# A change to a kernel

A Trainium2 kernel in raw Bass. Each change is traced through the code before it is run; then its result is given, and at the end why.

## The kernel

This version passes the check below. Parts that the changes do not touch are left out, as marked.

~~~python
import concourse.bass as bass
from concourse import mybir
from contextlib import ExitStack
def gnn_kernel(nc, a, out, stop_after=9):
    f32, bf16 = mybir.dt.float32, mybir.dt.bfloat16
    i32, u32, i16, u16 = mybir.dt.int32, mybir.dt.uint32, mybir.dt.int16, mybir.dt.uint16
    ALU, ACT, AX = mybir.AluOpType, mybir.ActivationFunctionType, mybir.AxisListType
    ds = bass.ds
    P = 128
    N, D = a["x"].shape
    E = a["src"].shape[0]
    NB = -(-N // P)
# ... lines 13 to 18 left out
    RW = D + H
    G = 8
    HALVES = 2
    TILES = -(-E // P)
    STEPS = -(-(TILES + NB - 1) // (G * HALVES)) * G * HALVES
    TILES = STEPS - NB + 1
    GROUPS = STEPS // G
    ROWS = TILES * P
    EP = 125
    EC = E // EP
    assert EP * EC == E and EC % (2 * G) == 0
    CH = -(-TILES // P)
    NO_KEY = 20000
# ... lines 32 to 38 left out
    list_d = [dram(f"edge_list{l}", [ROWS, 2], i32) for l in range(2)]
# ... lines 40 to 42 left out
    with ctx:
        def sb(name, shape, dt):
            return ctx.enter_context(nc.sbuf_tensor(name, shape, dt))
        def sem(name):
            return ctx.enter_context(nc.semaphore(name))
        X = sb("X", [P, NB, D], f32)
        TAB = sb("TAB", [P, NB, RW], f32)
        ACC = sb("ACC", [P, NB, RW], f32)
        U = sb("U", [P, 2, NB * RW], f32)
# ... lines 52 to 56 left out
        onehot = sb("onehot", [P, HALVES, G, P], f32)
        far = onehot[:, :, :, :].rearrange("p h g d -> p h (g d)").bitcast(bf16)
        ohT = sb("ohT", [P, G, P], bf16)
        other = [sb(f"other{l}", [P, STEPS], u16) for l in range(2)]
        rel_key = [sb(f"rel_key{l}", [P, STEPS + G], i16) for l in range(2)]
        block_of = [sb(f"block_of{l}", [1, STEPS + G], i32) for l in range(2)]
        idx_slot = sb("idx_slot", [P, HALVES, G], u32)
        rec_slot = sb("rec_slot", [EP, HALVES, G, 2], i32)
        first_tile = [sb(f"first_tile{l}", [1, NB], i32) for l in range(2)]
        dinv = sb("dinv", [P, NB], f32)
        stat = sb("stat", [P, 4, NB], f32)
        deg = sb("deg", [P, NB], f32)
# ... lines 69 to 72 left out
        T2s = U[:, 1, 0:NB * SPLIT * H].bitcast(bf16).rearrange("p (b s t) -> p b s t", s=SPLIT, t=2 * H)
        spread = U[:, 0, 0:G * H * P].rearrange("p (k h d) -> p k h d", h=H, d=P)
# ... lines 75 to 77 left out
        small = sb("small", [P, HALVES, G, H], f32)
        small2 = sb("small2", [P, HALVES, G, H], f32)
        tmax = sb("tmax", [P, G, H], f32)
        iota_row = sb("iota_row", [P, P], f32)
        ident = sb("ident", [P, P], f32)
        below = sb("below", [P, P], f32)
        ones = sb("ones", [P, P], f32)
        pad_rec = sb("pad_rec", [(ROWS - E) // 8, 8, 2], i32)
# ... lines 86 to 91 stand in the diff
        whh = sb("whh", [P, 3 * D], f32)
        vec_names = ["L0_gnn_b", "L1_gnn_b", "L2_gnn_b_in", "L2_gnn_b_out", "L3_gnn_b1", "L3_gnn_g1", "L3_gnn_beta1",
                     "L3_gnn_b2", "L3_gnn_g2", "L3_gnn_beta2", "L3_gnn_a1_src", "L3_gnn_a1_dst", "L3_gnn_a2_src",
                     "L3_gnn_a2_dst"]
# ... lines 96 to 102 left out
        stage, stageT = (onehot[:, :, :, :].rearrange("p h g d -> p (h g d)")[:, t * MG * D:(t + 1) * MG * D]
# ... lines 104 to 107 left out
        nn = sb("nn", [P, D], f32)
        gt = sb("gt", [P, D], f32)
        bn = ohT[:, :, :].rearrange("p g d -> p (g d)").bitcast(f32).rearrange("p (g d) -> p g d", d=P)
        PS = ctx.enter_context(nc.psum_tensor("PS", [P, 8, 512], f32))
# ... lines 112 to 118 stand in the diff
                     "weighted", "dve_chain", "var_ready", "sd_ready", "mm_src_ready", "stage_ready", "tr_done",
                     "stageT_ready", "mm_ready", "mm_used", "table_ready", "table_stored", "gru_src", "gru_stage",
                     "gru_tr", "gru_T", "gru_a", "gru_a2", "gru_a2T", "gru_aT", "gru_gates", "gru_rz", "gru_pre",
                     "gru_n", "gru_used", "bn_src", "bn_sum", "elu_src", "elu_exp", "self_logit", "self_w", "out_ready",
# ... lines 123 to 125 left out
        def need(eng, name, value):
            if not (isinstance(value, int) and value <= 0):
                eng.wait_ge(s[name], value)
        def pairs(eng, body, groups=GROUPS, peel_last=False):
            last = groups - HALVES if peel_last else groups
            for h in range(HALVES):
                body(h, h)
            with eng.Fori(HALVES, last - 1, HALVES) as g0:
                for h in range(HALVES):
                    body(g0 + h, h)
            for g in range(last, groups):
                body(g, g % HALVES)
# ... lines 138 to 154 left out
        ACCf = ACC[:, :, :].rearrange("p b f -> p (b f)")
        TABf = TAB[:, :, :].rearrange("p b f -> p (b f)")
        PSf = PS[:, :, :].rearrange("p b f -> p (b f)")
        src_i = ACCf[0:EP, 0:EC].bitcast(i32)
        dst_i = ACCf[0:EP, EC:2 * EC].bitcast(i32)
        key_block = ACCf[0:EP, 2 * EC:3 * EC]
        mask, scan, prod, pos = (U[0:EP, 0, t * EC:(t + 1) * EC] for t in range(4))
        rec = [TABf[0:EP, 2 * EC * l:2 * EC * (l + 1)].bitcast(i32).rearrange("p (j x) -> p j x", x=2) for l in range(2)]
        place = [onehot[0:EP, :, :, :].rearrange("p h g d -> p (h g d)")[:, 0:EC].bitcast(i32),
# ... lines 164 to 173 stand in the diff
            return PS[:, 6, 2 * H * SPLIT * k:2 * H * SPLIT * (k + 1)]
        @block.sync
        def _(sp):
# ... lines 177 to 182 stand in the diff
                sp.dma_start(vec[:, n, :], flat.partition_broadcast(P)).then_inc(s["vec_loaded"], 16)
            for n, name in enumerate(W_names):
                sp.dma_start(Wt[:, n, :], a[name]).then_inc(s["w_loaded"], 16)
            sp.dma_start(wih[:, :, :], a["L2_gnn_w_ih"].rearrange("(t p) n -> p t n", p=P)).then_inc(s["w_loaded"], 16)
            sp.dma_start(whh[:, :], a["L2_gnn_w_hh"]).then_inc(s["w_loaded"], 16)
            sp.dma_start(gru_b[:, 0, :], a["L2_gnn_b_ih"].rearrange("(o n) -> o n", o=1)).then_inc(s["w_loaded"], 16)
            sp.dma_start(gru_b[:, 1, :], a["L2_gnn_b_hh"].rearrange("(o n) -> o n", o=1)).then_inc(s["w_loaded"], 16)
            sp.wait_ge(s["pad_ready"], 3)
            sp.dma_start(X[:, 0:NB - 1, :], a["x"][0:(NB - 1) * P, :].rearrange("(b p) f -> p b f", p=P))\
              .then_inc(s["x_loaded"], 16)
            sp.dma_start(X[0:TAIL, NB - 1, :], a["x"][(NB - 1) * P:N, :]).then_inc(s["x_loaded"], 16)
            for l in range(2):
# ... lines 195 to 201 stand in the diff
                sp.dma_start(chunk[:, 0:CH - 1, :],
                             list_d[l][0:full, :].rearrange("(c q e) x -> q c (e x)", q=P, e=P))\
                  .then_inc(s["chunk_loaded"], 16)
                sp.dma_start(chunk[0:TILES - (CH - 1) * P, CH - 1, :],
                             list_d[l][full:ROWS, :].rearrange("(q e) x -> q (e x)", e=P))\
                  .then_inc(s["chunk_loaded"], 16)
            def spill_at(g):
                return spill_d[g] if isinstance(g, int) else spill_d[ds(g, 1), :, :].rearrange("g p r -> (g p) r")
            for n, (kind, l, t) in enumerate(PASSES):
                if t is not None and l == 0:
                    sp.wait_ge(s["table_ready"], t + 1)
                    sp.dma_start(table_d[t].rearrange("(b p) f -> p b f", p=P), TAB[:, :, :])\
                      .then_inc(s["table_stored"], 16)
                if kind == "max":
                    def store(g, h):
                        sp.wait_ge(landed_sem(n, h), landed(n, g, h))
# ... lines 218 to 220 left out
                if kind == "att":
                    for h in range(HALVES):
                        sp.wait_ge(s[f"spilled{h}"], 8 * max_base[n])
# ... lines 224 to 228 left out
            sp.wait_ge(s["w_loaded"], 16 * (len(W_names) + 4))
            sp.wait_ge(s["out_ready"], 1)
            sp.dma_start(out[0:(NB - 1) * P, :].rearrange("(b p) f -> p b f", p=P), X[:, 0:NB - 1, :])\
              .then_inc(s["out_stored"], 16)
            sp.dma_start(out[(NB - 1) * P:N, :], X[0:TAIL, NB - 1, :]).then_inc(s["out_stored"], 16)
            sp.wait_ge(s["out_stored"], 32)
        @block.gpsimd
        def _(pool):
            g_ = nc.gpsimd
            g_.memset(X[:, NB - 1, :], 0.0).then_inc(s["pad_ready"], 1)
            g_.memset(pad_rec[:, :, 0:1], NO_KEY).then_inc(s["pad_ready"], 1)
            g_.memset(pad_rec[:, :, 1:2], 0).then_inc(s["pad_ready"], 1)
            g_.iota(iota_row[:, :], pattern=[[1, P]], base=0, channel_multiplier=0,
                    allow_small_or_imprecise_dtypes=True).then_inc(s["const_ready"], 1)
            g_.memset(ones[:, :], 1.0).then_inc(s["const_ready"], 1)
            g_.memset(ident[:, :], 0.0).then_inc(s["const_ready"], 1)
            g_.memset(below[:, :], 0.0).then_inc(s["const_ready"], 1)
            pool.wait_ge(s["const_ready"], 4)
            g_.affine_select(out=ident[:, :], in_=ident[:, :], compare_op=ALU.not_equal, fill=1.0, base=0,
# ... lines 248 to 263 stand in the diff
                            out=list_d[l][:, :], out_offset=bass.IndirectOffsetOnAxis(ap=idx_slot[0:EP, h, k:k + 1], axis=0),
# ... lines 265 to 272 stand in the diff
                        pool.wait_ge(s["weights"], g + (att_base[n] + 1))
                        feats = rows[:, h, :, 0:D].rearrange("p g (h f) -> p g h f", f=FH)
                        g_.tensor_tensor(feats, feats, rows[:, h, :, D:RW].unsqueeze(3).broadcast_to([P, G, H, FH]),
                                         ALU.mult).then_inc(s["weighted"], 1)
                    pairs(pool, weigh)
                if t is None:
                    continue
                if n == FIRST_MAX:
                    for h in range(HALVES):
# ... lines 282 to 284 left out
                def gather(g, h, n=n, kind=kind, l=l, t=t):
                    if not (isinstance(g, int) and g + landed_base(n) < HALVES):
                        pool.wait_ge(landed_sem(n, h), (g - h) * (16 * G // 2) + 16 * G * (landed_base(n) // 2))
                        pool.sem_inc(s["pool_turn"])
                    g_.tensor_copy(idx_slot[:, h, :], other[l][:, ds(g * G, G)]).then_inc(s["idx_copied"], 1)
                    pool.wait_ge(s["idx_copied"], g + (gather_base[n] + 1))
                    pool.sem_inc(s["pool_turn"])
                    pool.wait_ge(s["groups_done"], g + (n * GROUPS - 1))
                    pool.sem_inc(s["pool_turn"])
                    if kind == "max" and not (isinstance(g, int) and g + max_base[n] < HALVES):
                        pool.wait_ge(s[f"spilled{h}"], (g - h) * 8 + 8 * max_base[n])
                        pool.sem_inc(s["pool_turn"])
# ... lines 297 to 302 left out
        def _(act):
# ... lines 304 to 310 left out
            def dense_copies(src):
# ... lines 312 to 314 left out
                with act.Fori(0, NMG, 1) as g:
                    c_.activation(stage[:, :, :], src[:, ds(g * MG, MG), 0:D], ACT.Copy).then_inc(s["stage_ready"], 1)
# ... lines 317 to 332 left out
            with act.Fori(0, NB, 1) as b:
                c_.activation(stage[:, 0, :], TAB[:, ds(b, 1), 0:D], ACT.Copy).then_inc(s["gru_stage"], 1)
                c_.activation(stage[:, 1, :], ACC[:, ds(b, 1), 0:D], ACT.Copy).then_inc(s["gru_stage"], 1)
                c_.activation(stage[:, 2, :], ACC2[:, ds(b, 1), 0:D], ACT.Copy).then_inc(s["gru_stage"], 1)
# ... lines 337 to 351 left out
            for j, n in enumerate(atts):
                dense_copies(UA)
                def spread_heads(g, h):
                    mb = max_base[n - 1]
                    act.wait_ge(s["onehot_ready"], g + ((n - 1) * GROUPS + 1))
                    act.wait_ge(landed_sem(n - 1, h), landed(n - 1, g, h))
                    for k in range(G):
                        if not (isinstance(g, int) and g + mb < 1):
                            act.wait_ge(s["max_ready"], g * G + ((mb - 1) * G + k + 1))
                        for hd in range(H - k % 2):
                            last = c_.activation(spread[:, k, hd, :], far[:, h, k * P:(k + 1) * P], ACT.Identity,
                                                 scale=FAR, bias=rows[:, h, k, D + hd:D + hd + 1])
                        last.then_inc(s["act_spread"], 1)
                pairs(act, spread_heads)
                def turn(g):
# ... lines 367 to 369 left out
                    c_.activation(ohT[:, :, :].rearrange("p k e -> p (k e)"), PSf[:, 6 * 512:6 * 512 + G * P], ACT.Copy)\
                      .then_inc(s["turn_copied"], 1)
                turn(0)
                def att(g, h):
                    act.wait_ge(s["logits"], g + (att_base[n] + 1))
                    c_.activation(rows[:, h, :, D:RW], small[:, h, :, :], ACT.Exp).then_inc(s["weights"], 1)
                    if not (isinstance(g, int) and g + 1 >= GROUPS):
                        turn(g + 1)
                pairs(act, att, peel_last=True)
# ... lines 379 to 381 left out
                act.wait_ge(s["elu_src"], j + 1)
                c_.activation(UB, UB, ACT.Exp).then_inc(s["elu_exp"], 1)
        @block.tensor
# ... lines 385 to 392 stand in the diff
            def turn_tables(l):
                for x in range(2):
                    pe.wait_ge(s["chunk_split"], 4 * l + 2 * x + 2)
                    for c in range(CH):
                        n = min(P, TILES - c * P)
                        last = t_.transpose(PSf[:, c * P:c * P + n], split[0:n, c, :], ident[0:n, 0:n])
                    last.then_inc(s["chunk_turned"], 1)
            mms = [0]
            def dense(weight):
# ... lines 402 to 405 left out
                with pe.Fori(0, NMG, 1) as g:
                    pe.wait_ge(s["stage_ready"], g + (NMG * n + 1))
                    for k in range(MG):
                        last = t_.transpose(PSf[:, k * P:(k + 1) * P], stage[:, k, :], ident[:, :])
                    last.then_inc(s["tr_done"], 1)
                    pe.wait_ge(s["stageT_ready"], g + (NMG * n + 1))
                    pe.wait_ge(s["mm_used"], g + (NMG * n + 1))
                    for k in range(MG):
                        last = t_.matmul(PSf[:, 1024 + k * P:1024 + (k + 1) * P], stageT[:, k, :], weight,
                                         start=True, stop=True)
                    last.then_inc(s["mm_ready"], 1)
            def psum_free(n, g):
                need(pe, "sums_used", n * GROUPS if isinstance(g, int) and g < HALVES else g + (n * GROUPS - 1))
            def sum_pass(n, kind, l):
                def body(g, h):
                    pe.wait_ge(s["onehot_ready"], g + (n * GROUPS + 1))
                    if kind == "agg":
                        pe.wait_ge(landed_sem(n, h), landed(n, g, h))
                    psum_free(n, g)
                    for k in range(G):
# ... lines 426 to 432 stand in the diff
            def max_pass(n):
                mb = max_base[n]
                def body(g, h):
                    if isinstance(g, int) and g == 0:
                        psum_free(n, g)
                    for k in range(G):
                        pe.wait_ge(s["act_spread"], g * G + (mb * G + k + 1))
                        if k % 2:
                            pe.wait_ge(s["dve_spread"], g * (G // 2) + (mb * (G // 2) + k // 2 + 1))
                        if not (isinstance(g, int) and g + mb < 1):
                            pe.wait_ge(s["max_used"], g * G + ((mb - 1) * G + k + 1))
                        for hd in range(H):
                            last = t_.transpose(PS[:, k, hd * P:(hd + 1) * P], spread[:, k, hd, :], ident[:, :])
                        last.then_inc(s["max_ready"], 1)
                    pe.wait_ge(s["max_ready"], g * G + (mb + 1) * G)
                    pe.sem_inc(s["groups_done"])
                pairs(pe, body)
            def att_pass(n):
                regs = [pe.alloc_register(f"pe_block{k}_{n}") for k in range(G)]
                def expand(g, h):
                    if isinstance(g, int) and g == 0:
                        psum_free(n, 0)
                    pe.wait_ge(s["onehot_ready"], g + (n * GROUPS + 1))
                    if not (isinstance(g, int) and g + att_base[n] < 1):
                        pe.wait_ge(s["logits"], g + att_base[n])
                    for k in range(G):
                        last = t_.transpose(PSf[:, 6 * 512 + k * P:6 * 512 + (k + 1) * P], onehot[:, h, k, :],
                                            ident[:, :])
                    last.then_inc(s["turned"], 1)
# ... lines 462 to 464 left out
                    for k in range(G):
                        last = t_.matmul(exp_slot(k), ohT[:, k, :], T2s[:, ds(blocks[k], 1), :, :].rearrange("p b s t -> p (b s t)"),
                                         start=True, stop=True)
                    last.then_inc(s["expanded"], 1)
                pe.wait_ge(s["t2_ready"], att_base[n] // GROUPS + 1)
                expand(0, 0)
                def body(g, h):
                    if not (isinstance(g, int) and g + 1 >= GROUPS):
                        expand(g + 1, 1 - h)
                    pe.wait_ge(s["weighted"], g + (att_base[n] + 1))
                    psum_free(n, g)
                    for k in range(G):
                        last = t_.matmul(agg_slot(h, k), onehot[:, h, k, :], rows[:, h, k, 0:RW], start=True, stop=True)
                    last.then_inc(s["groups_done"], 1)
# ... lines 479 to 502 left out
            with pe.Fori(0, NB, 1) as b:
                pe.wait_ge(s["gru_stage"], b * 3 + 3)
                for k in range(3):
                    last = t_.transpose(PS[:, 0, k * P:(k + 1) * P], stage[:, k, :], ident[:, :])
                last.then_inc(s["gru_tr"], 1)
# ... lines 508 to 512 left out
                for k in range(2):
                    last = t_.transpose(PS[:, 2, k * P:(k + 1) * P], a2[:, k, :], ident[:, :])
                last.then_inc(s["gru_a2T"], 1)
# ... lines 516 to 532 left out
        def _(dve):
            v_ = nc.vector
            chained = [0]
            def link(ins):
                chained[0] += 1
                ins.then_inc(s["dve_chain"], 1)
                dve.wait_ge(s["dve_chain"], chained[0])
            def looped(i, per):
                count = [0]
                start = chained[0]
                def link_in(ins, ahead=0):
                    count[0] += 1
                    assert count[0] <= per
                    ins.then_inc(s["dve_chain"], 1)
# ... lines 547 to 558 stand in the diff
                                        accum_out=cnt[0:EP, 0, ds(b, 1)]))
# ... lines 560 to 566 stand in the diff
                link(v_.tensor_tensor(start, upto, total, ALU.subtract))
                link(v_.tensor_copy(cnt_i[0:1, :], start[0:1, :]))
                link(v_.tensor_scalar(first_tile[l][:, :], cnt_i[0:1, :], 7, None, ALU.arith_shift_right))
                link(v_.tensor_tensor(start, start, PS[0:EP, 1, 0:NB], ALU.add))
                with dve.Fori(0, NB, 1) as b:
                    lk = looped(b, 4)
                    lk(v_.tensor_scalar(mask, key_block, iota_row[0:EP, ds(b, 1)], None, ALU.is_equal))
                    lk(v_.tensor_tensor_scan(scan, mask, mask, cnt[0:EP, 3, ds(b, 1)], ALU.add, ALU.max))
                    lk(v_.tensor_tensor(prod, mask, scan, ALU.mult))
                    lk(v_.tensor_tensor(pos, pos, prod, ALU.add))
# ... lines 577 to 616 stand in the diff
            def over_features(st):
                return st.unsqueeze(2).broadcast_to([P, NB, D])
            def sqrt_by_act():
                tick["var"] += 1
                dve.sem_inc(s["var_ready"])
                dve.wait_ge(s["sd_ready"], tick["var"])
            def norm_relu(dst):
                var, mean = stat[:, 0, :], stat[:, 1, :]
                link(v_.tensor_reduce(mean, X[:, :, :], AX.X, ALU.add))
                link(v_.tensor_scalar(mean, mean, 1.0 / D, None, ALU.mult))
                link(v_.tensor_tensor(dst, X[:, :, :], over_features(mean), ALU.subtract))
                link(v_.tensor_tensor(UB, dst, dst, ALU.mult))
                link(v_.tensor_reduce(var, UB, AX.X, ALU.add))
# ... lines 630 to 632 left out
                link(v_.scalar_tensor_tensor(dst, dst, 0.0, over_features(mean), ALU.max, ALU.mult))
            def dense_results(take):
                n = tick["mm"]
                tick["mm"] += 1
                dve.sem_inc(s["mm_src_ready"])
                with dve.Fori(0, NMG, 1) as g:
                    dve.wait_ge(s["mm_ready"], g + (NMG * n + 1))
                    take(PSf[:, 1024:1024 + MG * D].rearrange("p (k f) -> p k f", f=D), ds(g * MG, MG))\
                        .then_inc(s["mm_used"], 1)
                dve.wait_ge(s["mm_used"], NMG * (n + 1) + 1)
            regs = [dve.alloc_register(f"dve_block{k}") for k in range(G)]
            def blocks_of(l, g):
# ... lines 645 to 654 stand in the diff
            def add_sums(n, l, g, h, accs, lk):
                dve.wait_ge(s["groups_done"], g + (n * GROUPS + 1))
                for k, b in enumerate(blocks_of(l, g)):
                    acc = accs[k % len(accs)]
                    at = (slice(None), ds(b, 1)) + (slice(None),) * (len(acc.shape) - 2)
# ... lines 660 to 678 stand in the diff
                    for k in range(1, G, 2):
                        v_.tensor_scalar(spread[:, k, H - 1, :], far[:, h, k * P:(k + 1) * P], FAR,
                                         rows[:, h, k, RW - 1:RW], ALU.mult, ALU.add).then_inc(s["dve_spread"], 1)
                    for k in range(G):
                        dve.wait_ge(s["max_ready"], g * G + (max_base[n] * G + k + 1))
                        v_.tensor_reduce(tmax[:, k, :], PS[:, k, :].rearrange("p (h e) -> p h e", e=P), AX.X, ALU.max)\
                          .then_inc(s["max_used"], 1)
                    lk = looped(g, G)
                    dve.wait_ge(s["max_used"], g * G + (max_base[n] + 1) * G)
                    for k, b in enumerate(blocks):
                        m = M[:, k % 2, ds(b, 1), :]
                        lk(v_.tensor_tensor(m, m, tmax[:, k, :].unsqueeze(1), ALU.max), ahead=0 if k == G - 1 else 1)
                    dve.sem_inc(s["sums_used"])
                pairs(dve, body, peel_last=True)
                chained[0] += GROUPS * G
# ... lines 694 to 701 left out
            def att_pass(n):
                PER = 4 + G
                make_onehot(n, 0, 0, 0)
                def body(g, h):
                    first = looped(g, PER)
                    dve.wait_ge(s["expanded"], g + (att_base[n] + 1))
                    first(v_.tensor_reduce(terms[:, :, :], PS[:, 6, 0:2 * H * G * SPLIT]
                                           .rearrange("p (g s t) -> p g t s", s=SPLIT, t=2 * H), AX.X, ALU.add))
                    dve.wait_ge(s[f"reload{h}"], reloaded(n, g, h))
                    first(v_.tensor_tensor(small[:, h, :, :], rows[:, h, :, D:RW], terms[:, :, 0:H], ALU.add))
                    first(v_.scalar_tensor_tensor(small2[:, h, :, :], small[:, h, :, :], SLOPE, small[:, h, :, :],
                                                  ALU.mult, ALU.max))
                    first(v_.tensor_tensor(small[:, h, :, :], small2[:, h, :, :], terms[:, :, H:2 * H], ALU.subtract))
                    dve.sem_inc(s["logits"])
                    if not (isinstance(g, int) and g + 1 >= GROUPS):
                        make_onehot(n, 0, g + 1, 1 - h)
                    if isinstance(g, int) and g == 0:
                        dve.sem_inc(s["dve_chain"], G)
                    else:
                        add_sums(n, 0, g - 1, 1 - h, (ACC[:, :, :], ACC_ODD), first)
                pairs(dve, body, peel_last=True)
                chained[0] += GROUPS * PER + G
                start = chained[0] - G
                count = [0]
                def last(ins, ahead=0):
                    count[0] += 1
                    ins.then_inc(s["dve_chain"], 1)
                    dve.wait_ge(s["dve_chain"], start + count[0] - ahead)
                add_sums(n, 0, GROUPS - 1, (GROUPS - 1) % HALVES, (ACC[:, :, :], ACC_ODD), last)
                link(v_.tensor_tensor(ACC[:, :, :], ACC[:, :, :], ACC_ODD, ALU.add))
# ... lines 732 to 746 stand in the diff
            if stop_after < 1:
                link(v_.tensor_tensor(X[:, :, :], UA, over_features(deg[:, :]), ALU.add))
                return finish()
            link(v_.tensor_scalar(dinv[:, :], deg[:, :], 1.0, None, ALU.add))
# ... lines 751 to 766 stand in the diff
            link(v_.scalar_tensor_tensor(X[:, :, :], UA, 0.0, X[:, :, :], ALU.max, ALU.add))
            if stop_after < 2:
                return finish()
            norm_relu(TAB[:, :, 0:D])
            dve.sem_inc(s["table_ready"])
            link(v_.memset(ACC[:, :, :], 0.0))
            sum_pass(2, 0, ACC[:, :, :])
            link(v_.tensor_tensor(UA, ACC[:, :, 0:D], TAB[:, :, 0:D], ALU.add))
            dense_results(lambda ps, blk: v_.tensor_tensor(X[:, blk, :], X[:, blk, :], ps, ALU.add))
            link(v_.tensor_tensor(X[:, :, :], X[:, :, :], over_nodes(V("L1_gnn_b")), ALU.add))
# ... lines 777 to 779 left out
            dve.sem_inc(s["table_ready"])
            link(v_.memset(ACC[:, :, :], 0.0))
# ... lines 782 to 792 left out
            dve.sem_inc(s["gru_src"])
            with dve.Fori(0, NB, 1) as b:
                lk = looped(b, 8)
# ... lines 796 to 799 left out
                dve.sem_inc(s["gru_a2"])
# ... lines 801 to 803 left out
                dve.sem_inc(s["gru_pre"])
# ... lines 805 to 814 left out
            for j in range(layers):
# ... lines 816 to 820 left out
                dve.sem_inc(s["table_ready"])
# ... lines 822 to 834 left out
                dve.sem_inc(s["t2_ready"])
# ... lines 836 to 839 left out
                dve.sem_inc(s["self_logit"])
# ... lines 841 to 849 left out
                dve.sem_inc(s["bn_src"])
# ... lines 851 to 855 left out
                dve.sem_inc(s["bn_src"])
# ... lines 857 to 865 left out
                dve.sem_inc(s["elu_src"])
# ... lines 867 to 891 left out
~~~

## The check

Each version is built for the chip and then run in the instruction-level simulator with its race detector on. The run must end, and the outputs must be finite and agree with the reference within bounds. A version can fail by a data race, a semaphore race, a deadlock, NaN or inf, wrong values, a read of memory that it has not written, or a refusal by the build. The simulator fills memory that was never written with NaN and refuses most reads of bytes that still belong to an earlier tile.

## Change 1, to the kernel above

~~~diff
--- before.py
+++ after.py
@@ -86,6 +86,11 @@
         step_cnt = sb("step_cnt", [P, 2], f32)
         cnt = sb("cnt", [P, 4, NB], f32)
         cnt_i = sb("cnt_i", [P, NB], i32)
+        ones16 = sb("ones16", [P, 1], bf16)
+        next_key = sb("next_key", [EP, 2], i32)
+        next_block = sb("next_block", [EP, 1], f32)
+        falls = sb("falls", [EP, 2], f32)
+        unsorted = sb("unsorted", [1, 1], i32)
         W_names = ["L0_gnn_W", "L1_gnn_W", "L2_gnn_W_in", "L2_gnn_W_out", "L3_gnn_W1", "L3_gnn_W2"]
         Wt = sb("Wt", [P, len(W_names), D], f32)
         wih = sb("wih", [P, 2, 3 * D], f32)
@@ -112,7 +117,8 @@
         s = {}
         for name in ["edges_loaded", "vec_loaded", "w_loaded", "x_loaded", "const_ready", "pad_ready", "pad_stored",
                      "counts_ready", "prefix_ready", "placed0", "placed1", "rec_copied", "rec_landed0", "rec_landed1",
-                     "rec_issued", "scattered", "chunk_loaded", "chunk_split", "chunk_turned", "chunk_free",
+                     "rec_issued", "listed0", "listed1", "next_loaded", "order_ready",
+                     "order_summed", "unsorted_known", "rec_stored", "table_chain", "chunk_loaded", "chunk_split", "chunk_turned", "chunk_free",
                      "tables_ready", "idx_copied", "pool_turn", "rows_landed0", "rows_landed1", "rows_landed2", "rows_landed3",
                      "onehot_ready", "groups_done", "sums_used", "far_ready", "max_ready", "max_used", "spilled0",
                      "spilled1", "reload0", "reload1", "turned", "turn_copied", "act_spread", "dve_spread", "expanded", "logits", "weights",
@@ -164,10 +170,15 @@
                  rows[0:EP, :, :, :].rearrange("p h g r -> p (h g r)")[:, 0:EC].bitcast(i32)]
         chunk = ACCf[:, 0:CH * 2 * P].bitcast(i32).rearrange("p (c r) -> p c r", r=2 * P)
         split = ACCf[:, CH * 2 * P:CH * 3 * P].rearrange("p (c e) -> p c e", e=P)
-        tile_tab = U[:, 1, 0:2 * TILES]
-        step_tab = U[:, 1, 2 * TILES:2 * TILES + STEPS + TILES]
-        block_row = U[0:1, 0, 0:STEPS + TILES]
-        zero_row = U[0:1, 0, STEPS + TILES:STEPS + 2 * TILES]
+        tabs = U[:, :, :].rearrange("p t f -> p (t f)").bitcast(i16)
+        key_tab, other_tab = (tabs[:, x * 2 * TILES:(x + 1) * 2 * TILES] for x in range(2))
+        key_step, other_step, block_row = (tabs[:, 4 * TILES + x * (STEPS + TILES):4 * TILES + (x + 1) * (STEPS + TILES)]
+                                           for x in range(3))
+        block_row = block_row[0:1, :]
+        zero_row = tabs[0:1, 4 * TILES + 3 * (STEPS + TILES):5 * TILES + 3 * (STEPS + TILES)]
+        step_sum = U[:, 1, 0:STEPS]
+        step_upto = U[:, 1, STEPS:2 * STEPS + 1]
+        block_upto = U[:, 1, 2 * STEPS + 2:2 * STEPS + 3 + NB]
         def agg_slot(h, k):
             return PS[:, 3 * h + k // PER_BANK, (k % PER_BANK) * RW:(k % PER_BANK) * RW + RW]
         def exp_slot(k):
@@ -177,6 +188,8 @@
             for t, name in ((0, "src"), (1, "dst")):
                 sp.dma_start((src_i, dst_i)[t],
                              a[name].rearrange("(p j) -> p j", p=EP)).then_inc(s["edges_loaded"], 16)
+            sp.dma_start(next_key[0:EP - 1, :], a["dst"].rearrange("(p j) -> p j", p=EP)[1:EP, 0:2])\
+              .then_inc(s["next_loaded"], 16)
             for n, name in enumerate(vec_names):
                 v = a[name]
                 flat = v if len(v.shape) == 1 else v.rearrange("h f -> (h f)")
@@ -195,7 +208,7 @@
                 sp.dma_start(list_d[l][E:ROWS, :].rearrange("(p j) x -> p j x", j=8), pad_rec[:, :, :])\
                   .then_inc(s["pad_stored"], 16)
             for l in range(2):
-                sp.wait_ge(s["scattered"], l + 1)
+                sp.wait_ge(s[f"listed{l}"], 1)
                 sp.wait_ge(s["pad_stored"], 32)
                 sp.wait_ge(s["chunk_free"], l + 1)
                 full = (CH - 1) * P * P
@@ -248,16 +261,23 @@
                              pattern=[[-1, P]], channel_multiplier=1).then_inc(s["const_ready"], 1)
             g_.affine_select(out=below[:, :], in_=below[:, :], compare_op=ALU.is_ge, fill=1.0, base=0,
                              pattern=[[-1, P]], channel_multiplier=1).then_inc(s["const_ready"], 1)
-            for l in range(2):
+            pool.wait_ge(s["placed0"], 2)
+            pool.wait_ge(s["unsorted_known"], 1)
+            breaks = pool.value_load(unsorted[0:1, 0:1], min_val=0, max_val=E)
+            with pool.If(breaks == 0):
+                g_.dma_start(list_d[0][0:E, :].rearrange("(p j) x -> p j x", p=EP), rec[0]).then_inc(s["rec_stored"], 16)
+                pool.wait_ge(s["rec_stored"], 16)
+                pool.sem_inc(s["listed0"])
+            def scatter_list(l, before):
                 pool.wait_ge(s[f"placed{l}"], 3)
-                def scatter(g, h, l=l):
+                def scatter(g, h):
                     n_col = EC // G
-                    if not (isinstance(g, int) and g + l * n_col < HALVES):
-                        pool.wait_ge(s[f"rec_landed{h}"], (g - h) * 64 + l * n_col * 64)
+                    if not (isinstance(g, int) and g + before * n_col < HALVES):
+                        pool.wait_ge(s[f"rec_landed{h}"], (g - h) * 64 + before * n_col * 64)
                         pool.sem_inc(s["pool_turn"])
                     g_.tensor_copy(rec_slot[:, h, :, :], rec[l][:, ds(g * G, G), :]).then_inc(s["rec_copied"], 1)
                     g_.tensor_copy(idx_slot[0:EP, h, :], place[l][:, ds(g * G, G)]).then_inc(s["rec_copied"], 1)
-                    pool.wait_ge(s["rec_copied"], g * 2 + (2 + l * n_col * 2))
+                    pool.wait_ge(s["rec_copied"], g * 2 + (2 + before * n_col * 2))
                     pool.sem_inc(s["pool_turn"])
                     for k in range(G):
                         g_.indirect_dma_start(
@@ -265,8 +285,11 @@
                             in_=rec_slot[:, h, k, :], in_offset=None).then_inc(s[f"rec_landed{h}"], 16)
                 pairs(pool, scatter, EC // G)
                 for h in range(HALVES):
-                    pool.wait_ge(s[f"rec_landed{h}"], 64 * (EC // G) * (l + 1))
-                pool.sem_inc(s["scattered"])
+                    pool.wait_ge(s[f"rec_landed{h}"], 64 * (EC // G) * (before + 1))
+                pool.sem_inc(s[f"listed{l}"])
+            scatter_list(1, 0)
+            with pool.If(breaks != 0):
+                scatter_list(0, 1)
             for n, (kind, l, t) in enumerate(PASSES):
                 if kind == "att":
                     def weigh(g, h, n=n):
@@ -385,8 +408,11 @@
         def _(pe):
             t_ = nc.tensor
             pe.wait_ge(s["const_ready"], 6)
-            for l in range(2):
-                pe.wait_ge(s["counts_ready"], l + 1)
+            pe.wait_ge(s["order_ready"], 1)
+            t_.matmul(PS[0:EP, 2, 0:2], ones[0:EP, 0:EP], falls[:, :], start=True, stop=True)\
+              .then_inc(s["order_summed"], 1)
+            for turn in range(2):
+                pe.wait_ge(s["counts_ready"], turn + 1)
                 t_.matmul(PS[0:EP, 0, 0:NB], ones[0:EP, 0:EP], cnt[0:EP, 0, :], start=True, stop=True)
                 t_.matmul(PS[0:EP, 1, 0:NB], below[0:EP, 0:EP], cnt[0:EP, 0, :], start=True, stop=True)\
                   .then_inc(s["prefix_ready"], 1)
@@ -426,7 +452,7 @@
                         if kind == "agg":
                             last = t_.matmul(agg_slot(h, k), onehot[:, h, k, :], rows[:, h, k, 0:RW], start=True, stop=True)
                         else:
-                            last = t_.matmul(agg_slot(h, k)[:, 0:1], onehot[:, h, k, :], ones[:, 0:1],
+                            last = t_.matmul(PS[:, 3 * h, k:k + 1], far[:, h, k * P:(k + 1) * P], ones16[:, :],
                                              start=True, stop=True)
                     last.then_inc(s["groups_done"], 1)
                 pairs(pe, body)
@@ -547,12 +573,26 @@
                     need(dve, "dve_chain", i * per + (start + count[0] - ahead))
                 return link_in
             tick = dict(placed=0, var=0, mm=0, table=0)
-            def place_list(l, key, oth):
+            def block_of_keys(key):
                 turn_i = mask.bitcast(i32)
                 link(v_.tensor_scalar(turn_i, key, 7, None, ALU.arith_shift_right))
                 link(v_.tensor_copy(key_block, turn_i))
+            def records(l, key, oth):
                 v_.tensor_copy(rec[l][:, :, 0], key).then_inc(s[f"placed{l}"], 1)
                 v_.tensor_copy(rec[l][:, :, 1], oth).then_inc(s[f"placed{l}"], 1)
+            def check_order():
+                dve.wait_ge(s["next_loaded"], 16)
+                link(v_.memset(falls[:, :], 0.0))
+                link(v_.tensor_tensor(mask[:, 0:EC - 1], key_block[:, 0:EC - 1], key_block[:, 1:EC], ALU.is_gt))
+                link(v_.tensor_reduce(falls[:, 0:1], mask[:, 0:EC - 1], AX.X, ALU.add))
+                link(v_.tensor_scalar(next_key[0:EP - 1, :], next_key[0:EP - 1, :], 7, None, ALU.arith_shift_right))
+                link(v_.tensor_copy(next_block[0:EP - 1, :], next_key[0:EP - 1, 0:1]))
+                link(v_.tensor_tensor(falls[0:EP - 1, 1:2], key_block[0:EP - 1, EC - 1:EC], next_block[0:EP - 1, :],
+                                      ALU.is_gt))
+                dve.sem_inc(s["order_ready"])
+                dve.wait_ge(s["order_summed"], 1)
+                v_.tensor_reduce(unsorted[:, :], PS[0:1, 2, 0:2], AX.X, ALU.add).then_inc(s["unsorted_known"], 1)
+            def place_list(l, turn):
                 with dve.Fori(0, NB, 1) as b:
                     lk = looped(b, 1)
                     lk(v_.tensor_scalar(mask, key_block, iota_row[0:EP, ds(b, 1)], 0.0, ALU.is_equal, ALU.add,
@@ -560,7 +600,7 @@
                 chained[0] += NB
                 link(v_.memset(pos, -1.0))
                 dve.sem_inc(s["counts_ready"])
-                dve.wait_ge(s["prefix_ready"], l + 1)
+                dve.wait_ge(s["prefix_ready"], turn + 1)
                 total, upto, start = (cnt[0:EP, t, :] for t in (1, 2, 3))
                 link(v_.tensor_copy(total, PS[0:EP, 0, 0:NB]))
                 link(v_.tensor_tensor_scan(upto, total, total, 0.0, ALU.add, ALU.max))
@@ -577,40 +617,37 @@
                 chained[0] += 4 * NB
                 v_.tensor_copy(place[l], pos).then_inc(s[f"placed{l}"], 1)
                 dve.wait_ge(s[f"placed{l}"], 3)
-            def step_tables(l):
-                link(v_.memset(zero_row, 0.0))
-                link(v_.memset(step_cnt[:, 0:2], 0.0))
+            def tile_tables(l):
                 dve.wait_ge(s["chunk_loaded"], 32 * (l + 1))
                 tail = TILES - (CH - 1) * P
-                for x in range(2):
+                for x, tab in ((0, key_tab), (1, other_tab)):
                     v_.tensor_copy(split[:, 0:CH - 1, :],
                                    chunk[:, 0:CH - 1, :].rearrange("p c (e x) -> p c e x", x=2)[:, :, :, x])\
                       .then_inc(s["chunk_split"], 1)
                     v_.tensor_copy(split[0:tail, CH - 1, :],
                                    chunk[0:tail, CH - 1, :].rearrange("p (e x) -> p e x", x=2)[:, :, x])\
                       .then_inc(s["chunk_split"], 1)
-                    link(v_.memset(tile_tab[:, TILES:2 * TILES], 0.0 if x else float(NO_KEY)))
+                    link(v_.memset(tab[:, TILES:2 * TILES], 0 if x else NO_KEY))
                     dve.wait_ge(s["chunk_turned"], 2 * l + x + 1)
-                    link(v_.tensor_copy(tile_tab[:, 0:TILES], PSf[:, 0:TILES]))
-                    with dve.Fori(0, NB, 1) as b:
-                        lk = looped(b, 1 if x else 4)
-                        t0 = dve.value_load(first_tile[l][0:1, ds(b, 1)], min_val=0, max_val=TILES - 1)
-                        if x == 0:
-                            lk(v_.tensor_scalar(step_tab[:, ds(t0 + b, TILES)], tile_tab[:, ds(t0, TILES)],
-                                                step_cnt[:, 0:1], None, ALU.add))
-                            lk(v_.tensor_scalar(block_row[:, ds(t0 + b, TILES)], zero_row, step_cnt[0:1, 1:2], None,
-                                                ALU.add))
-                            lk(v_.tensor_scalar(step_cnt[:, 0:1], step_cnt[:, 0:1], -float(P), None, ALU.add))
-                            lk(v_.tensor_scalar(step_cnt[:, 1:2], step_cnt[:, 1:2], 1.0, None, ALU.add))
-                        else:
-                            lk(v_.tensor_scalar(step_tab[:, ds(t0 + b, TILES)], tile_tab[:, ds(t0, TILES)],
-                                                0.0, None, ALU.add))
-                    chained[0] += NB * (1 if x else 4)
-                    if x == 0:
-                        link(v_.tensor_copy(rel_key[l][:, 0:STEPS], step_tab[:, 0:STEPS]))
-                        link(v_.tensor_copy(block_of[l][:, 0:STEPS], block_row[:, 0:STEPS]))
-                    else:
-                        link(v_.tensor_copy(other[l][:, :], step_tab[:, 0:STEPS]))
+                    link(v_.tensor_copy(tab[:, 0:TILES], PSf[:, 0:TILES]))
+                link(v_.memset(zero_row, 0))
+                link(v_.memset(step_cnt[:, 0:2], 0.0))
+            def step_tables_of_block(l, b):
+                def lk(i, ins):
+                    ins.then_inc(s["table_chain"], 1)
+                    dve.wait_ge(s["table_chain"], b * 5 + (NB * 5 * l + i))
+                t0 = dve.value_load(first_tile[l][0:1, ds(b, 1)], min_val=0, max_val=TILES - 1)
+                lk(1, v_.tensor_scalar(key_step[:, ds(t0 + b, TILES)], key_tab[:, ds(t0, TILES)],
+                                       step_cnt[:, 0:1], None, ALU.add))
+                lk(2, v_.tensor_scalar(other_step[:, ds(t0 + b, TILES)], other_tab[:, ds(t0, TILES)],
+                                       0.0, None, ALU.add))
+                lk(3, v_.tensor_scalar(block_row[:, ds(t0 + b, TILES)], zero_row, step_cnt[0:1, 1:2], None, ALU.add))
+                lk(4, v_.tensor_scalar(step_cnt[:, 0:1], step_cnt[:, 0:1], -float(P), None, ALU.add))
+                lk(5, v_.tensor_scalar(step_cnt[:, 1:2], step_cnt[:, 1:2], 1.0, None, ALU.add))
+            def finish_tables(l):
+                link(v_.tensor_copy(rel_key[l][:, 0:STEPS], key_step[:, 0:STEPS]))
+                link(v_.tensor_copy(other[l][:, :], other_step[:, 0:STEPS]))
+                link(v_.tensor_copy(block_of[l][:, 0:STEPS], block_row[:, 0:STEPS]))
                 dve.sem_inc(s["tables_ready"])
             def over_nodes(v):
                 return v.unsqueeze(1).broadcast_to([P, NB, D])
@@ -645,10 +682,9 @@
                 dve.sem_inc(s["dve_turn"])
                 dve.load(regs, block_of[l][0:1, ds(g * G, G)])
                 return [dve.snap(r, min_val=0, max_val=NB - 1) for r in regs]
-            def make_onehot(n, l, g, h, op=ALU.is_equal):
+            def make_onehot(n, l, g, h, op=ALU.is_equal, ring16=False):
                 need(dve, "groups_done", n * GROUPS + g - 1 if isinstance(g, int) else g + (n * GROUPS - 1))
-                out = onehot[:, h, :, :] if op == ALU.is_equal else \
-                    far[:, h, 0:G * P].rearrange("p (g d) -> p g d", d=P)
+                out = far[:, h, 0:G * P].rearrange("p (g d) -> p g d", d=P) if ring16 else onehot[:, h, :, :]
                 v_.tensor_tensor(out, iota_row[:, :].unsqueeze(1).broadcast_to([P, G, P]),
                                  rel_key[l][:, ds(g * G, G)].unsqueeze(2).broadcast_to([P, G, P]), op)\
                   .then_inc(s["onehot_ready"], 1)
@@ -660,19 +696,50 @@
                     term = agg_slot(h, k)[:, 0:1] if len(acc.shape) == 2 else agg_slot(h, k).unsqueeze(1)
                     lk(v_.tensor_tensor(acc[at], acc[at], term, ALU.add), ahead=0 if k == G - 1 else len(accs) - 1)
                 dve.sem_inc(s["sums_used"])
-            def sum_pass(n, l, *accs):
+            def degree_pass(n, l):
+                make_onehot(n, l, 0, 0, ring16=True)
+                def body(g, h):
+                    if not (isinstance(g, int) and g + 1 >= GROUPS):
+                        make_onehot(n, l, g + 1, 1 - h, ring16=True)
+                    dve.wait_ge(s["groups_done"], g + (n * GROUPS + 1))
+                    v_.tensor_copy(step_sum[:, ds(g * G, G)], PS[:, 3 * h, 0:G]).then_inc(s["sums_used"], 1)
+                pairs(dve, body, peel_last=True)
+                link(v_.memset(step_upto[:, 0:1], 0.0))
+                dve.wait_ge(s["sums_used"], (n + 1) * GROUPS)
+                link(v_.tensor_tensor_scan(step_upto[:, 1:], step_sum, step_sum, 0.0, ALU.add, ALU.max))
+                link(v_.tensor_copy(block_upto[:, NB:NB + 1], step_upto[:, STEPS:STEPS + 1]))
+                with dve.Fori(0, NB, 1) as b:
+                    lk = looped(b, 1)
+                    t0 = dve.value_load(first_tile[l][0:1, ds(b, 1)], min_val=0, max_val=TILES - 1)
+                    lk(v_.tensor_copy(block_upto[:, ds(b, 1)], step_upto[:, ds(t0 + b, 1)]))
+                chained[0] += NB
+                link(v_.tensor_tensor(deg[:, :], block_upto[:, 1:NB + 1], block_upto[:, 0:NB], ALU.subtract))
+            def sum_pass(n, l, *accs, beside=None):
                 make_onehot(n, l, 0, 0)
                 def body(g, h):
                     if not (isinstance(g, int) and g + 1 >= GROUPS):
                         make_onehot(n, l, g + 1, 1 - h)
                     add_sums(n, l, g, h, accs, looped(g, G))
-                pairs(dve, body, peel_last=True)
+                if beside is None:
+                    pairs(dve, body, peel_last=True)
+                else:
+                    for h in range(HALVES):
+                        body(h, h)
+                    with dve.Fori(0, NB, 1) as b:
+                        for h in range(HALVES):
+                            body(b * HALVES + (HALVES + h), h)
+                        beside(b)
+                    with dve.Fori(HALVES * (NB + 1), GROUPS - HALVES - 1, HALVES) as g0:
+                        for h in range(HALVES):
+                            body(g0 + h, h)
+                    for h in range(HALVES):
+                        body(GROUPS - HALVES + h, h)
                 chained[0] += GROUPS * G
             def max_pass(n):
-                make_onehot(n, 0, 0, 0, ALU.not_equal)
+                make_onehot(n, 0, 0, 0, ALU.not_equal, ring16=True)
                 def body(g, h):
                     if not (isinstance(g, int) and g + 1 >= GROUPS):
-                        make_onehot(n, 0, g + 1, 1 - h, ALU.not_equal)
+                        make_onehot(n, 0, g + 1, 1 - h, ALU.not_equal, ring16=True)
                     blocks = blocks_of(0, g)
                     dve.wait_ge(landed_sem(n, h), landed(n, g, h))
                     dve.wait_ge(s["onehot_ready"], g + (n * GROUPS + 1))
@@ -732,15 +799,24 @@
             dve.wait_ge(s["const_ready"], 6)
             dve.wait_ge(s["edges_loaded"], 32)
             dve.sem_inc(s["mm_used"])
-            place_list(0, dst_i, src_i)
-            place_list(1, src_i, dst_i)
+            link(v_.memset(ones16[:, :], 1.0))
+            block_of_keys(dst_i)
+            records(0, dst_i, src_i)
+            check_order()
+            block_of_keys(src_i)
+            records(1, src_i, dst_i)
+            place_list(1, 0)
+            block_of_keys(dst_i)
+            place_list(0, 1)
             dve.sem_inc(s["chunk_free"])
-            step_tables(0)
+            tile_tables(0)
             dve.sem_inc(s["chunk_free"])
+            with dve.Fori(0, NB, 1) as b:
+                step_tables_of_block(0, b)
+            finish_tables(0)
             dve.wait_ge(s["x_loaded"], 32)
             norm_relu(UA)
-            link(v_.memset(deg[:, :], 0.0))
-            sum_pass(0, 0, deg[:, :])
+            degree_pass(0, 0)
             dve.wait_ge(s["vec_loaded"], 16 * len(vec_names))
             def finish():
                 dve.sem_inc(s["out_ready"])
@@ -751,16 +827,17 @@
             sqrt_by_act()
             link(v_.reciprocal(stat[:, 2, :], dinv[:, :]))
             link(v_.tensor_copy(dinv[:, :], stat[:, 2, :]))
-            dve.wait_ge(s["scattered"], 2)
+            dve.wait_ge(s["listed1"], 1)
             link(v_.memset(TAB[:, :, D:RW], 1.0))
             def scaled(ps, blk):
                 return v_.tensor_tensor(TAB[:, blk, 0:D], ps, dinv[:, blk].unsqueeze(2).broadcast_to([P, MG, D]),
                                         ALU.mult)
             dense_results(scaled)
             dve.sem_inc(s["table_ready"])
-            step_tables(1)
+            tile_tables(1)
             link(v_.memset(ACC[:, :, :], 0.0))
-            sum_pass(1, 0, ACC[:, :, :])
+            sum_pass(1, 0, ACC[:, :, :], beside=lambda b: step_tables_of_block(1, b))
+            finish_tables(1)
             link(v_.tensor_tensor(UA, ACC[:, :, 0:D], TAB[:, :, 0:D], ALU.add))
             link(v_.tensor_tensor(UA, UA, over_features(dinv[:, :]), ALU.mult))
             link(v_.tensor_tensor(UA, UA, over_nodes(V("L0_gnn_b")), ALU.add))
~~~

### Trace

1. The diff, hunk by hunk:
 - New small tensors: `ones16`, `next_key`, `next_block`, `falls`, `unsorted`.
 - Semaphores: `scattered` goes; `listed0/1`, `next_loaded`, `order_ready`, `order_summed`, `unsorted_known`, `rec_stored`, `table_chain` come.
 - Step tables become i16 views of all of U; `step_sum`, `step_upto`, `block_upto` sit in `U[:, 1]`.
 - SP loads `next_key`; the chunk load waits on `listed{l}`.
 - Pool reads `unsorted` and branches: a straight store of list 0, or its scatter after list 1.
 - PE adds a matmul into bank 2; the degree matmul is bf16 into `PS[:, 3 * h, k:k + 1]`.
 - DVE splits `place_list`, adds `check_order`, splits `step_tables`, adds `degree_pass`, and adds `beside` to `sum_pass`.

2. Order check. Who writes each operand? `next_key` rows 0..EP-2 come from the DMA behind `next_loaded` 16. `falls` is fully cleared, so row EP-1 of column 1 holds 0. `mask`, `key_block` and `next_block` steps are each linked. PE waits `order_ready` 1, which follows the last link, and `ones` is covered by `const_ready` 6. The output `PS[0:EP, 2, 0:2]` is the sum over partitions, and DVE reads it after `order_summed` 1. All bytes read have been written.

3. Is `tensor_reduce(unsorted[:, :], ...)` with an i32 output legal? VectorE may read fp32 PSUM and write SBUF, and the count is small and exact in fp32. Whether the builder treats a 4-byte integer sum as low precision is not shown; the Trainium skill does not say. This stays a residual risk, not a finding.

4. The unsorted reduce has no DVE wait of its own. Can a later PE write to bank 2 collide? The next PE writes there come from `turn_tables` or `dense`. `turn_tables(0)` needs `chunk_split`, which DVE issues after `chunk_loaded`, which SP starts after `listed0`, which pool raises after waiting on `unsorted_known`. That chain closes it. The two prefix matmuls in between use banks 0 and 1 only.

5. Pool wait `placed0` >= 2. Increments 1 and 2 come from `records(0, ...)`; the third is after `place_list(0, 1)`, many linked instructions later. The skill's PSUM page describes VectorE as a strict FIFO, so the third cannot stand in for the first two. `rec[0]` is therefore complete before the straight store.

6. Pool counts. For n = EC/8 columns groups, each half gets n/2 groups of 8 × 16 = 128, or 64n per list. `scatter_list(1, 0)` ends at 64n. The optional `scatter_list(0, 1)` starts at `before * n_col * 64` = 64n, and `rec_copied` starts at 2n. For g = 0, h = 0 its wait is 64n; for g = 2 it is 64n + 128. These agree. `listed0` is raised in exactly one of the two exclusive branches. The gather's first idx_slot writes follow the completed waits of the scatter.

7. Deadlock? PE takes order_ready, then counts_ready 1 and 2. DVE gives order_ready, then `place_list(1, 0)` and `place_list(0, 1)` with prefix_ready 1 and 2. Pool needs placed1 = 3 from the first, placed0 = 3 from the second. SP waits listed0 first and listed1 second, while pool never waits for SP's chunk in this stretch. No cycle.

8. Do the buffers stay alive? `rec[1]` in TAB and `place[1]` in rows are read by the scatter of list 1. The TAB memset waits `listed1` 1. The reads of `rec[0]` and `place[0]` (in onehot) are finished before `listed0`, and DVE reaches `degree_pass` only past `chunk_loaded` 32. src_i and dst_i die before the first `chunk_free`. The removed `scattered` 2 wait is thus covered by both semaphores.

9. i16 tables. The last b gives t0 + b <= TILES - 1 + NB - 1 = STEPS - 1, and the write ends at STEPS - 1 + TILES, inside STEPS + TILES. Total i16 use is 8·TILES + 3·STEPS, less than twice the older f32 use of 3·TILES + STEPS on one half, against both halves of U. Key 20000 minus 128·b stays outside 0..127 for NB below 156, as rel_key was already i16. The new i16 staging of the other endpoint holds a node number below NO_KEY.

10. `table_chain`: trip 0 of list 0 waits 1..5, trip 1 waits 6..10, list 1 starts at 5·NB + 1. Counts match five increments per trip. `step_cnt` is read by 1 and 3 before 4 and 5 write, each waited. `split` is reused for x = 1 only after `chunk_turned` for x = 0 and the linked PSUM copy.

11. `degree_pass`. Group 0 writes bank 0, group 1 bank 3, group 2 bank 0. PE at g = 2 waits sums_used 1, the copy of group 0; at g = 3 it waits 2. Eight matmuls each start a single-column group, so clearing has_written bits never loses data: nothing accumulates. Both operands are bf16, and only `far[:, h, 0:G * P]`, which make_onehot wrote, is read. The scan waits sums_used GROUPS, so every column of step_sum has landed.

12. Is the sum per block right? Block b owns steps t0_b + b to t0_{b+1} + b, since block b + 1 overwrites from t0_{b+1} + b + 1. `step_upto` at t0_b + b is the sum before that step, and slot NB takes `STEPS`. The difference is the degree; foreign keys fall outside 0..127. ADD then MAX on nonnegative counts keeps the running sum. UA, taken as the first half of U (its definition is left out), is not overwritten by step_sum in the second.

13. `beside`. Groups 0, 1; then b = 0 takes 2, 3; b = NB - 1 takes 2NB, 2NB + 1; the next loop begins at 2NB + 2 and stops before GROUPS - 3; then the last two. This needs GROUPS >= 2NB + 6. If E were near 16N, GROUPS would be about 17NB/8, so a large NB would fit. N and E are not printed, so this cannot be closed numerically. `looped(g, G)` counts stay aligned because the tables use their own semaphore.

14. List 1 tables fill U during pass 1. Are UA readers finished? `dense_results` waits all mm_used, which implies the ACT stage copies and the matmuls. The pass reads rel_key[0] and block_of[0], while `finish_tables(1)` writes index 1 before UA is rewritten. No overlap.

15. The printed lines leave no fault. Remaining risks are the group count of step 13, and the builder's view of the i32 reduce and the pool branch. The riskiest new access is the reuse of all U and of rec[0] beside the branch; `sp.wait_ge(s[f"listed{l}"], 1)` with the later chunk wait closes it. The forecast is a pass.

Verdict before the run: it passes the check (chance of passing: 77 in 100).

### Result

The version was refused by the build.

~~~text
ValueError: Not accumulating in float32! This might be a precision bug. Fix or silence `with nc.allow_low_precision(reason=...):`
  line 967, in kernel: gnn_kernel(nc, aps, out)
  line 558, in gnn_kernel: @block.vector
  line 805, in _: check_order()
  line 594, in check_order: v_.tensor_reduce(unsorted[:, :], PS[0:1, 2, 0:2], AX.X, ALU.add).then_inc(s["unsorted_known"], 1)
~~~

## Trying a fix

Step 3 raised this line as a residual risk: `v_.tensor_reduce(unsorted[:, :], PS[0:1, 2, 0:2], ...)` adds into an i32 output, and the build refuses it as "Not accumulating in float32!". The sum needs an fp32 output, converted afterwards; `next_block` is free then. The other printed reduces write fp32.

~~~diff
--- before.py
+++ after.py
@@ -592,5 +592,6 @@
                 dve.sem_inc(s["order_ready"])
                 dve.wait_ge(s["order_summed"], 1)
-                v_.tensor_reduce(unsorted[:, :], PS[0:1, 2, 0:2], AX.X, ALU.add).then_inc(s["unsorted_known"], 1)
+                link(v_.tensor_reduce(next_block[0:1, :], PS[0:1, 2, 0:2], AX.X, ALU.add))
+                v_.tensor_copy(unsorted[:, :], next_block[0:1, :]).then_inc(s["unsorted_known"], 1)
             def place_list(l, turn):
                 with dve.Fori(0, NB, 1) as b:
~~~

The reduce now writes fp32, and a copy converts the exact count to i32. The last reader of `next_block` was linked, and the new link orders reduce before copy; `looped` takes its start from `chained[0]`, so the extra increment shifts no count. No space is added. The build stopped early, so the Pool branch, the int16 tables and the GROUPS bound of step 13 are still untested; they carry the remaining risk. Chance of passing: 72 in 100.

The patched version passed the check.

The run confirms that a float32 sum followed by a conversion passes the check; the patched version was not run on a chip. The patch cures the fault for the check and keeps the whole change, at the price of one more linked Vector instruction. Adding the two `falls` columns in float32 before the matmul should serve too; that was not run. "The other printed reduces write fp32" guesses at `terms`, whose declaration is left out.

## Why change 1 failed

The deciding rule is the builder's own: an adding reduce on VectorE has to write float32 unless it stands inside `with nc.allow_low_precision(reason=...)`, and the builder looks at the dtype, not at the size of the sum. Before the change there was no order check and no `unsorted`, so these lines had no add into an integer. The Trainium skill's VectorE page gives an fp32 compute path exact for integers below 2^24, so the refused sum would probably have come out right; that was not run.

On a chip. The build refuses this version, so no program exists and nothing reaches a chip.

The trace in hindsight. Step 3 saw the right line, asked whether the builder "treats a 4-byte integer sum as low precision", and then closed it as "a residual risk, not a finding". It leaned on the exactness of a small count, which does not settle a check on the dtype. The check counts "a refusal by the build" as a failure, and `unsorted` is declared `i32` beside `falls` in `f32`. That was enough to rank this risk first, since a build refusal does not depend on the schedule. Step 15 repeats the risk, yet says "The printed lines leave no fault" and names the reuse of U and `rec[0]` as the riskiest access, while the refused line stood in the diff.

Step 9 sets counts in different units side by side without converting them. `8·TILES + 3·STEPS` counts i16 elements, which is 4·TILES + 1.5·STEPS float words, against 3·TILES + STEPS float words in the older half. Its conclusion that the views fit stands. Step 13's group count was left open; the patched version has the same loops and passed.

To carry over. When a change adds a reducing add on VectorE, read the destination's dtype: outside `nc.allow_low_precision`, an i32 output is refused by this builder's float32-accumulation check however small the sum. Accumulate in float32 and convert with a separate copy.
